# A change to a kernel

A Trainium2 kernel in raw Bass. Each change is traced through the code before it is run; then its result is given, and at the end why.

## The inputs

From the reference program:

~~~python
kernel_name = 'mk_gnn_preln_d1_gnn_r8_00ccca'
_drawn_inputs = setup_inputs
def setup_inputs(seed: int=0):
    np.random.seed(seed)
    _w = jnp.asarray
    def _rec_inputs():
        import jax
        import jax.numpy as jnp
        _gk = jax.random.key(seed)
        x = -0.0003713 + 1 * jax.random.normal(jax.random.fold_in(_gk, 1), (6250, 256), jnp.float32)
        _s = jax.random.randint(jax.random.fold_in(_gk, 2), (50000,), 0, 6250, jnp.int32)
        _d = jax.random.randint(jax.random.fold_in(_gk, 3), (50000,), 0, 6250, jnp.int32)
        _loop = jnp.arange(6250, dtype=jnp.int32)
        src = jnp.concatenate([_s, _d, _loop])
        dst = jnp.concatenate([_d, _s, _loop])
        _o = jnp.argsort(dst, stable=True)
        src = src[_o]
        dst = dst[_o]
        edge_attr_64 = -9.77346e-05 + 0.999888 * jax.random.normal(jax.random.fold_in(_gk, 12), (106250, 64), jnp.float32)
        return (x, src, dst, edge_attr_64)
    x, src, dst, edge_attr_64 = _rec_inputs()
    def _L0_gnn_setup():
        import jax, jax.numpy as jnp
        import numpy as np
        ALPHA = 0.2
        key = jax.random.key(seed)
        ks = jax.random.split(key, 6)
        N, E, F_IN, F_OUT, E_DIM = (6250, 100000, 256, 256, 64)
        h = jax.random.normal(ks[0], (N, F_IN), dtype=jnp.float32)
        e_feat = jax.random.normal(ks[1], (E, E_DIM), dtype=jnp.float32)
        W = jax.random.normal(ks[2], (F_OUT, F_IN), dtype=jnp.float32) * (1.0 / np.sqrt(F_IN))
        A = jax.random.normal(ks[3], (1, 2 * F_OUT + E_DIM), dtype=jnp.float32) * 0.05
        src = jax.random.randint(ks[4], (E,), 0, N, dtype=jnp.int32)
        dst = jax.random.randint(ks[5], (E,), 0, N, dtype=jnp.int32)
        return {'h': h, 'e_feat': e_feat, 'W': W, 'A': A, 'src': src, 'dst': dst}
    _L0_gnn_all = _L0_gnn_setup()
    _L0_gnn_in = {k: v for k, v in _L0_gnn_all.items() if k in ('W', 'A')}
    del _L0_gnn_all
    return {'x': x, 'src': src, 'dst': dst, 'edge_attr_64': edge_attr_64, 'L0_gnn_W': _L0_gnn_in['W'], 'L0_gnn_A': _L0_gnn_in['A']}
def setup_inputs(seed=0):
    import zlib
    import numpy as np
    out = dict(_drawn_inputs(seed))
    spreads = {}
    factors = {}
    for name, (base, spread) in spreads.items():
        noise = np.random.default_rng([zlib.crc32(name.encode()), seed]).standard_normal(out[name].shape)
        drawn = base * np.exp(spread * noise) if base else spread * noise
        out[name] = jnp.asarray(drawn.astype(out[name].dtype))
    for name, factor in factors.items():
        out[name] = (out[name] * factor).astype(out[name].dtype)
    return out
~~~

## The kernel

This version passes the check below. Parts that the changes do not touch are left out, as marked.

~~~python
from contextlib import ExitStack
import concourse.bass as bass
from concourse import mybir
from concourse.alu_op_type import AluOpType as ALU
ACT = mybir.ActivationFunctionType
F32 = mybir.dt.float32
BF16 = mybir.dt.bfloat16
I32 = mybir.dt.int32
I16 = mybir.dt.int16
AX = mybir.AxisListType
SLOPE = 0.2
EPS = 1e-5
# ... lines 13 to 19 stand in the diff
    return dict(in_=table, in_offset=bass.IndirectOffsetOnAxis(ap=index_column, axis=0), out_offset=None)
class Step:
    def __init__(self, c, i=None):
        self.c, self.i = c, i
    def times(self, m, add=0):
        rest = m * self.c + add
        if self.i is None:
            return rest
        assert rest >= 0, "a wait's value stays above zero"
        return UNROLL * m * self.i + rest
    def turns(self, n, d=0):
        rest = (self.c + d) // n
        return rest if self.i is None else UNROLL // n * self.i + rest
    def plus(self, d):
        return Step(self.c + d, self.i)
def wait(engine, semaphore, value):
    if not isinstance(value, int) or value > 0:
        engine.wait_ge(semaphore, value)
def gnn_kernel(nc, x, src, dst, edge_attr, W, A, out):
    N, F = x.shape
    E, FE = edge_attr.shape
    WN = CH = 125
    NW, NC = N // WN, E // CH
    assert N == NW * WN and E == NC * CH and F == 256
    KF = F // 128
    ONE, S, ROW = F, F + 1, F + 2
# ... lines 46 to 51 left out
    assert ON_PE == 2 * NP
    ST = F + 3
    G = NC // NW
    NB = NW + 1
    FRONT = 192
    PADDED = FRONT + CH * (NB * G - 2) + CH + HALO
# ... lines 58 to 71 stand in the diff
        def sb(name, shape, dt, where=top):
            return where.enter_context(nc.sbuf_tensor(name, shape, dt))
        def ps(name, shape, where=top):
            return where.enter_context(nc.psum_tensor(name, shape, F32))
        def sem(name, where=top):
            return where.enter_context(nc.semaphore(name))
# ... lines 78 to 83 left out
        rel_all = sb("rel_all", [CH, NB * G], F32)
        flag = sb("flag", [1, 1], I32)
        ae_bc = sb("ae_bc", [WN, FE], F32)
        WT = sb("WT", [128, KF, F], F32)
        ident = sb("ident", [128, 128], F32)
        with ExitStack() as ctx:
# ... lines 90 to 92 left out
            a_col = sb("a_col", [128, 2 * KF], F32, ctx)
            a_rep = sb("a_rep", [128, 2 * KF, WN], F32, ctx)
            ones = sb("ones", [128, WN], F32, ctx)
            uv_col = sb("uv_col", [128, KF, 2], F32, ctx)
# ... lines 97 to 104 left out
            rest = sb("rest", [WN, 2, NW], F32, ctx)
            rows = sb("rows", [RB, 2, 10, CH], I32, ctx)
            rows_f = sb("rows_f", [RB, 2, 10, CH], F32, ctx)
            first_node = sb("first_node", [CH, NB, G], I32, ctx)
# ... lines 109 to 115 stand in the diff
            line16 = sb("line16", [CH, EP], I16, ctx)
            rise = sb("rise", [CH, 2, EP], F32, ctx)
            low = sb("low", [CH, 6], F32, ctx)
            bad = sb("bad", [CH, 8], F32, ctx)
            bad_row = sb("bad_row", [1, 2], F32, ctx)
            turn_ps = ps("turn_ps", [128, NP + 1, 512], ctx)
            dots_ps = ps("dots_ps", [WN, ON_PE, 2], ctx)
            wt_ps = ps("wt_ps", [128, KF * F], ctx)
            uv_bc_ps = ps("uv_bc_ps", [WN, 2, F], ctx)
            small_ps = ps("small_ps", [128, 512], ctx)
            uv_ps = small_ps[:, 0:2 * KF]
# ... lines 127 to 161 left out
            pads_made = sem("pads_made", ctx)
            pads_out = sem("pads_out", ctx)
# ... lines 164 to 177 left out
            with nc.Block() as block:
                @block.sync
                def _(sp):
# ... lines 181 to 190 left out
                    for p, n in ((0, FRONT_P), (FRONT_P, CH - 1 - FRONT_P)):
                        sp.dma_start(line[p:p + n, :], bass.AP(tensor=dst.tensor, offset=dst.offset + EP * p,
                                                               ap=[[EP, n], [1, EP + HALO]])).then_inc(line_in, 16)
                    sp.dma_start(line[CH - 1:CH, 0:EP], dst[E - EP:E].rearrange("(p k) -> p k", p=1)).then_inc(line_in, 16)
                    line_of = lambda a: a.rearrange("(p k) -> p k", p=CH)
# ... lines 196 to 213 stand in the diff
                    for p, n in ((0, FRONT_P), (FRONT_P, WN - FRONT_P)):
                        sp.dma_start(table_tiles[p:p + n, NW - NT:NW - NT + ON_PE, :],
                                     hs[p:p + n, (NS - 1) % NH, 0:ON_PE, :]).then_inc(last_out, 16)
                    sp.wait_ge(line16_out, 16)
                    sp.wait_ge(last_out, 32)
                @block.gpsimd
                def _(pool):
                    nc.gpsimd.memset(ident[:], 0.0).then_inc(ident_made, 1)
                    pool.wait_ge(ident_made, 1)
# ... lines 223 to 229 stand in the diff
                    nc.gpsimd.iota(first_node[:], pattern=[[WN, NB], [0, G]], base=0,
                                   channel_multiplier=0).then_inc(iotas, 1)
                    nc.gpsimd.iota(node_i[:], pattern=[[WN, NW + 3]], base=-WN, channel_multiplier=1).then_inc(iotas, 1)
                    nc.gpsimd.iota(iota_i[:], pattern=[[1, 3 * WN]], base=-WN, channel_multiplier=0).then_inc(iotas, 1)
# ... lines 234 to 236 left out
                    for s in range(2):
                        pool.wait_ge(rows_in[s], 32)
                        nc.gpsimd.tensor_copy(rows_f[:, s], rows[:, s]).then_inc(rows_cast[s], 1)
                    def one(k):
                        h = k.c % NH
                        for j, (t0, t1, ready, value) in enumerate((
                                (0, ON_PE, s_kept, k.times(1, 1)),
                                (ON_PE, NT, dots_made, k.times(2 * ON_DVE, 2 * ON_DVE)))):
                            if k.c == NS - 1 and ready is s_kept:
# ... lines 246 to 264 left out
                def _(pe):
                    pe.wait_ge(ident_made, 2)
                    pe.wait_ge(weights_in, 48)
                    for f in range(KF):
                        for c in range(KF):
                            mm = nc.tensor.matmul(uv_ps[:, 2 * f:2 * f + 2], w_sb[:, c, 128 * f:128 * f + 128],
                                                  a_col[:, c::KF], start=(c == 0), stop=(c == KF - 1))
                    mm.then_inc(uv_summed, 1)
                    for s in range(2):
                        pe.wait_ge(a_rep_made, KF * (s + 1))
                        for c in range(KF):
                            mm = nc.tensor.matmul(uv_bc_ps[:, s, :], a_rep[:, KF * s + c, :], w_sb[:, c, :],
                                                  start=(c == 0), stop=(c == KF - 1))
                    mm.then_inc(uv_bc_summed, 1)
                    for a in range(KF):
                        for b in range(KF):
                            at = 128 * (KF * a + b)
                            mm = nc.tensor.transpose(wt_ps[:, at:at + 128], w_sb[:, b, 128 * a:128 * a + 128], ident[:])
                    mm.then_inc(wt_turned, 1)
                    def turn(k, q):
                        wait(pe, h_made, k.times(NT, 2 * q + 2))
                        for t in range(2):
                            for f in range(KF):
                                at = WN * (KF * t + f)
                                mm = nc.tensor.transpose(turn_ps[:, q, at:at + WN],
                                                         hs[:, k.c % NH, 2 * q + t, 128 * f:128 * f + 128],
                                                         ident[0:WN, 0:WN])
                        mm.then_inc(h_turned, 1)
                    def dots(k, q):
# ... lines 294 to 296 left out
                        for t in range(2):
                            for f in range(KF):
                                mm = nc.tensor.matmul(dots_ps[:, 2 * q + t, :], hT[:, q, t, f, :], uv_col[:, f, :],
                                                      start=(f == 0), stop=(f == KF - 1))
                        if q == NP - 1:
                            mm.then_inc(dots_done, 1)
                    pe.wait_ge(uv_kept, 1)
                    def turn_rows():
                        pe.wait_ge(wt_kept, 1)
                        pe.wait_ge(uv_bc_kept, 1)
                        for q in range(4):
                            pe.wait_ge(rows_cast[q // 2], 1)
                            for b in range(5):
                                mm = nc.tensor.transpose(turned_rows[q][0:CH, RB * b:RB * b + RB],
                                                         rows_f[:, q // 2, 5 * (q % 2) + b, :], ident[0:RB, 0:RB])
                            mm.then_inc(rows_turned, 1)
# ... lines 313 to 324 left out
                    nc.tensor.transpose(bad_ps, bad[:, 6:7], ident[0:CH, 0:CH]).then_inc(bad_turned, 1)
                @block.scalar
                def _(act):
                    act.dma_start(w_sb[:], W.rearrange("(c p) i -> p c i", p=128)).then_inc(weights_in, 16)
                    act.dma_start(a_col[:], A[0, 0:2 * F].rearrange("(c p) -> p c", p=128), allow_slow_non_contiguous=True).then_inc(weights_in, 16)
                    act.dma_start(ae_bc[:], A[0, 2 * F:2 * F + FE].partition_broadcast(WN)).then_inc(weights_in, 16)
                    for s, listed in ((0, src_rows), (1, dst_rows)):
                        for p, n in ((0, RB_P), (RB_P, RB - RB_P)):
                            act.dma_start(rows[p:p + n, s], listed[p:p + n]).then_inc(rows_in[s], 16)
# ... lines 334 to 336 left out
                    def relu(k, j):
                        h = k.c % 2
                        if j == 0:
                            wait(act, shift_made, k.times(1, 1))
                            for part in range(2):
                                wait(act, table_out[k.c % NH][part], 16 * (k.c // NH))
# ... lines 343 to 345 left out
                    def move(k, q):
                        wait(act, h_turned, k.times(NP, q + 1))
                        nc.scalar.copy(hT[:, q].rearrange("p t f n -> p (t f n)"),
                                       turn_ps[:, q, 0:2 * KF * WN]).then_inc(hT_kept, 1)
                    def one(k):
# ... lines 351 to 363 left out
                        nc.scalar.copy(hs[:, k.c % NH, 0:ON_PE, S], dots_ps[:, :, 0]).then_inc(s_kept, 1)
                        nc.scalar.copy(d_all[:, bass.ds(k.times(NT), ON_PE)], dots_ps[:, :, 1]).then_inc(dots_free, 1)
# ... lines 366 to 374 left out
                    nc.scalar.copy(WT[:].rearrange("p a f -> p (a f)"), wt_ps[:]).then_inc(wt_kept, 1)
# ... lines 376 to 382 left out
                def _(dve):
                    links = 9
                    def dot(k, j, s):
# ... lines 386 to 390 left out
                        nc.vector.tensor_tensor_reduce(junk[:, s, :], hs[:, k.c % NH, ON_PE + j, 0:F], uv_bc[:, s, :],
                                                       1.0, 0.0, ALU.mult, ALU.add, kept).then_inc(dots_made, 1)
                    def edges():
# ... lines 394 to 410 left out
                        for n, (m, a) in enumerate(((-1, -WN), (-1, 0), (1, 1 - WN), (1, 1 - 2 * WN), (-1, 0), (-1, 1))):
                            nc.vector.tensor_scalar(bad[:, n:n + 1], low[:, n:n + 1], float(m), float(a), ALU.mult,
                                                    ALU.add).then_inc(lows, 1)
                        dve.wait_ge(lows, 12)
                        nc.vector.tensor_reduce(bad[:, 6:7], bad[:, 0:6], AX.X, ALU.max).then_inc(bads, 3)
                    def normal(k, dots_of=None):
# ... lines 417 to 420 left out
                        for j in range(NT):
                            if j % GRP == 0:
                                wait(dve, x_in[h][j // GRP], 32 * k.turns(2, 2))
# ... lines 424 to 443 left out
                        nc.vector.tensor_scalar(nt["var"][:], nt["sq_all"][:], 1.0 / F, EPS, ALU.mult,
                                                ALU.add).then_inc(var_made, 1)
# ... lines 446 to 462 left out
                        nc.vector.scalar_tensor_tensor(out=shift[:, h], in0=nt["sum"][:], scalar=-0.5,
                                                       in1=rstd[:, h], op0=ALU.mult,
                                                       op1=ALU.mult).then_inc(shift_made, 1)
                        assert n[0] == links
                    nc.vector.memset(line[96:CH, EP:EP + HALO], PAD_NODE).then_inc(line_set, 1)
# ... lines 468 to 507 left out
        sorted_path(nc, shared)
        general_path(nc, shared)
def sorted_path(nc, g):
# ... lines 511 to 517 stand in the diff
        "WN", "CH", "NW", "NC", "NB", "G", "F", "FE", "KF", "ROW", "S", "FRONT"))
    GE = G * CH
    WIDE = CH + 2 * HALO
    LEFT, RIGHT = SHARED + 1, SHARED - 1
    chunk_list = ([(-1, G - RIGHT + b) for b in range(RIGHT)] + [(0, b) for b in range(G)]
                  + [(1, b) for b in range(LEFT)])
    PER_WINDOW = len(chunk_list)
    parts = [range(0, 6), range(6, 12), range(12, 17), range(17, 22), range(22, PER_WINDOW)]
    EARLY = 4
    assert RIGHT + G == 22
    def in_window(w, n):
        kb, b = chunk_list[n]
        if w.i is not None:
            return True
        return 0 <= G * (w.c + kb) - 1 + b < NC
    with ExitStack() as ctx:
        def sb(name, shape, dt):
            return ctx.enter_context(nc.sbuf_tensor(name, shape, dt))
        def ps(name, shape):
            return ctx.enter_context(nc.psum_tensor(name, shape, F32))
        def sem(name):
            return ctx.enter_context(nc.semaphore(name))
        FULL = 128
        rows = sb("gathered_rows", [FULL, UNROLL, G, ROW], F32)
        index = sb("index", [FULL, UNROLL, G], I32)
# ... lines 543 to 550 stand in the diff
        d_dst = sb("d_dst", [CH, G], F32)
# ... lines 552 to 558 stand in the diff
        both = sb("both", [CH, 2, G], F32)
        leaky = sb("leaky", [CH, 2, G], F32)
        below = sb("below", [CH, G], F32)
        ex = sb("ex", [CH, 2, G], F32)
# ... lines 563 to 565 left out
        agg = sb("agg", [WN, F], F32)
        aggT = sb("aggT", [128, KF, WN], F32)
        o = sb("o", [WN, 2, F], F32)
        acc = ps("acc", [WN, 2, 512])
# ... lines 570 to 577 stand in the diff
        index_cleared = sem("index_cleared")
        gathered = [sem(f"gathered{s}") for s in range(UNROLL)]
# ... lines 580 to 597 stand in the diff
        ex_made = sem("ex_made")
        rel_kept = sem("rel_kept")
        wts_made = sem("wts_made")
        wts_used = sem("wts_used")
        den_made = sem("den_made")
        agg_made = sem("agg_made")
        agg_turned = sem("agg_turned")
        aggT_kept = sem("aggT_kept")
        z_made = sem("z_made")
        o_made = sem("o_made")
# ... lines 608 to 610 left out
        def steps(engine, one):
            turns = (NW - 2) // UNROLL - 1
            for c in range(UNROLL):
# ... lines 614 to 619 left out
        def has(k, d, n):
            return k.i is not None or 0 <= k.c + d < n
# ... lines 622 to 627 left out
        with nc.Block() as block:
            @block.sync
            def _(sp):
                def load(k):
                    h = k.c % 2
                    edges = k.times(GE)
                    wait(sp, prepared, k.times(1, -1))
                    if has(k, 0, NW):
                        for p, n in ((0, FRONT_P), (FRONT_P, CH - FRONT_P)):
                            sp.dma_start(ef[p:p + n, h], edge_attr[bass.ds(edges, GE), :].rearrange(
                                "(g p) c -> p g c", p=CH)[p:p + n]).then_inc(loaded[h], 16)
                    sp.dma_start(dst_bc[:, h], dst16_pad[bass.ds(edges, GE)].partition_broadcast(128)
                                 ).then_inc(loaded[h], 16)
                    sp.dma_start(dst_wide[:, h], wide_rows(dst_pad, k)).then_inc(loaded[h], 16)
                def wide_rows(padded, k):
                    at = padded[bass.ds(k.times(GE, FRONT - CH - HALO), (G - 1) * CH + WIDE)]
                    return bass.AP(tensor=at.tensor, offset=at.offset, ap=[[CH, G], [1, WIDE]])
                def one(k):
# ... lines 646 to 657 stand in the diff
                        for p, n in ((0, FRONT_P), (FRONT_P, WN - FRONT_P)):
                            sp.dma_start(out[bass.ds(w.times(WN, p), n), :], o[p:p + n, h]).then_inc(stored[h], 16)
                def body():
                    load(Step(0))
                    load(Step(1))
# ... lines 663 to 667 left out
            def _(pool):
                def one(k):
                    s = k.c % UNROLL
                    if not has(k, 0, NW):
# ... lines 672 to 675 left out
                    for j in range(G):
                        pool.indirect_dma_start(out=rows[:, s, j, :],
                                                **on_row(table, index[:, s, j:j + 1])).then_inc(gathered[s], 16)
                def body():
                    nc.gpsimd.memset(index[:], 0).then_inc(index_cleared, 1)
                    pool.sem_inc(slot_free, UNROLL)
# ... lines 682 to 684 left out
            def _(pe):
                def targets(k):
                    h = k.c % 2
                    wait(pe, is_dst_made, k.times(1, 1))
                    wait(pe, d_kept, k.times(1, -1))
                    here = [b for b in range(G) if k.i is not None or k.c < 2 or G * k.c - 1 + b < NC]
                    for b in here:
                        hot = [(is_dst[:, CH * b:CH * b + CH], 1)]
# ... lines 693 to 697 left out
                        for n, (one_hot, w) in enumerate(hot):
                            mm = nc.tensor.matmul(d_ps[:, h, 3 * b:3 * b + 3], one_hot, d3_now[:, h, w, :],
                                                  start=(n == 0), stop=(n == len(hot) - 1))
                    mm.then_inc(d_summed, 1)
                def sums(w, part):
                    mine = [n for n in parts[part] if in_window(w, n)]
                    if mine:
                        wait(pe, wts_made, w.times(5, part))
                    first = next(n for n in range(PER_WINDOW) if in_window(w, n))
                    last = max(n for n in range(PER_WINDOW) if in_window(w, n))
                    for n in mine:
                        kb, b = chunk_list[n]
                        chunk = G * (w.c + kb) - 1 + b
                        mm = nc.tensor.matmul(acc[:, w.c % 2, 0:F + 1], wts[:, n, :],
                                              rows[0:CH, chunk // G % UNROLL, chunk % G, 0:F + 1],
                                              start=(n == first), stop=(n == last))
                    if mine:
                        mm.then_inc(wts_used, 1)
# ... lines 716 to 760 stand in the diff
                if_sorted(pe, body)
            @block.scalar
            def _(act):
                def indices(k):
                    nc.scalar.copy(index[0:CH, k.c % UNROLL, :], src_all[:, bass.ds(k.times(G), G)]).then_inc(index_made, 1)
                def one(k):
# ... lines 767 to 779 stand in the diff
                        nc.scalar.mul(agg[:], acc[:, h, 0:F], den[:, 1:2]).then_inc(agg_made, 1)
                        wait(act, agg_turned, k.times(1, -1))
                        wait(act, z_made, k.times(1, -2))
                        nc.scalar.copy(aggT[:].rearrange("p k n -> p (k n)"),
                                       aggT_ps[:].rearrange("p k n -> p (k n)")).then_inc(aggT_kept, 1)
                    if has(k, 0, NB):
                        wait(act, below_made, k.times(1, 1))
                        nc.scalar.activation(ex[:, h, :], below[:], ACT.Exp).then_inc(ex_made, 1)
                def body():
                    act.wait_ge(index_cleared, 1)
                    indices(Step(0))
                    indices(Step(1))
                    steps(act, one)
# ... lines 793 to 799 stand in the diff
                        dve.wait_ge(loaded[h], 16 * n_loads * k.turns(2, 2))
                    else:
                        dve.wait_ge(loaded[h], 16 * (n_loads * k.turns(2) + 2))
                    wait(dve, d_summed, k.times(1))
                    for to, of, w in ((slice(0, GE), slice(0, GE), 1),
                                      (slice(GE, GE + LEFT * CH), slice(0, LEFT * CH), 0),
                                      (slice(GE + LEFT * CH, None), slice(GE - RIGHT * CH, GE), 2)):
# ... lines 807 to 822 stand in the diff
                    dve.sem_inc(prepared, 1)
                def weights(w, part):
                    mine = [n for n in parts[part] if in_window(w, n)]
                    if not mine:
                        return
                    wait(dve, wts_used, w.times(5, part - 5) if w.i is not None or w.c else 0)
                    for n in mine:
                        kb, b = chunk_list[n]
                        h = (w.c + kb) % 2
                        at = WN * (1 - kb)
                        ins = nc.vector.tensor_scalar(wts[:, n, :], iota[:, at:at + WN], rel[:, h, b:b + 1],
                                                      ex[:, h, b:b + 1], ALU.is_equal, ALU.mult)
# ... lines 835 to 872 stand in the diff
                        dve.wait_ge(leaky_made, k.times(1, 1))
                        nc.vector.tensor_tensor(below[:], leaky[:, 0], leaky[:, 1], ALU.subtract).then_inc(below_made, 1)
                        dve.wait_ge(ex_made, k.times(1, 1))
# ... lines 876 to 893 stand in the diff
def general_path(nc, g):
    x_all, d_all, ae_bc, WT, ident, flag = (g[k] for k in ("x_all", "d_all", "ae_bc", "WT", "ident", "flag"))
    table, state, src, dst, edge_attr, out = (g[k] for k in ("table", "state", "src", "dst", "edge_attr", "out"))
    S, WN, CH, NW, NC, F, FE, KF, ROW, ST, N = (g[k] for k in ("S", "WN", "CH", "NW", "NC", "F", "FE", "KF", "ROW", "ST", "N"))
    DEN, MAX, DCOL = F, F + 1, F + 2
    with ExitStack() as ctx:
        def sb(name, shape, dt):
            return ctx.enter_context(nc.sbuf_tensor(name, shape, dt))
        def ps(name, shape):
            return ctx.enter_context(nc.psum_tensor(name, shape, F32))
        def sem(name):
            return ctx.enter_context(nc.semaphore(name))
# ... lines 906 to 910 left out
        ef = sb("g_ef", [CH, FE], F32)
# ... lines 912 to 919 left out
        row = sb("row", [CH, 2, CH], F32)
# ... lines 921 to 930 left out
        agg = sb("g_agg", [WN, F], F32)
        aggT = sb("g_aggT", [128, KF, WN], F32)
        ob = sb("g_ob", [WN, F], F32)
        aggT_ps = ps("g_aggT_ps", [128, KF, WN])
        z_ps = ps("g_z_ps", [WN, F])
# ... lines 936 to 938 left out
        gathered = sem("g_gathered")
# ... lines 940 to 950 left out
        agg_made = sem("g_agg_made")
        agg_turned = sem("g_agg_turned")
        aggT_kept = sem("g_aggT_kept")
        z_made = sem("g_z_made")
# ... lines 955 to 965 left out
        with nc.Block() as block:
            @block.sync
            def _(sp):
                def body():
# ... lines 970 to 975 left out
                    def load(c):
                        sp.dma_start(si[:], src[bass.ds(CH * c, CH)].rearrange("(p a) -> p a", a=1)).then_inc(loaded, 16)
                        sp.dma_start(di[:], dst[bass.ds(CH * c, CH)].rearrange("(p a) -> p a", a=1)).then_inc(loaded, 16)
                        sp.dma_start(ef[:], edge_attr[bass.ds(CH * c, CH), :]).then_inc(loaded, 16)
# ... lines 980 to 986 left out
                    with sp.Fori(0, NW) as w:
                        sp.wait_ge(ob_made, w + 1)
                        sp.dma_start(st[:], state[bass.ds(WN * w, WN), :]).then_inc(state_in, 16)
                        sp.wait_ge(ob_made, w + 2)
                        sp.dma_start(out[bass.ds(WN * w, WN), :], ob[:]).then_inc(stored, 16)
# ... lines 992 to 994 left out
            def _(pool):
                def body():
# ... lines 997 to 1001 left out
                    with pool.Fori(0, NC) as c:
                        pool.wait_ge(loaded, 48 * c + 48)
                        pool.sem_inc(pool_at, 1)
                        pool.indirect_dma_start(out=hg[:], **on_row(table, si[:])).then_inc(gathered, 16)
                        pool.indirect_dma_start(out=sg[:], **on_row(state, di[:])).then_inc(gathered, 16)
# ... lines 1007 to 1013 left out
            def _(pe):
                def body():
                    with pe.Fori(0, NC) as c:
                        pe.wait_ge(rep_made, 2 * c + 2)
                        for s in range(2):
                            mm = nc.tensor.transpose(row_ps[:, s, :], rep[:, s, :], ident[0:CH, 0:CH])
                        mm.then_inc(rows_turned, 1)
                        pe.wait_ge(wt_made, c + 1)
                        nc.tensor.matmul(sum_ps[:], wt[:], hg[:, 0:F + 1], start=True, stop=True).then_inc(summed, 1)
                    with pe.Fori(0, NW) as w:
                        pe.wait_ge(agg_made, w + 1)
                        for k in range(KF):
                            mm = nc.tensor.transpose(aggT_ps[:, k, :], agg[:, 128 * k:128 * k + 128], ident[0:WN, 0:WN])
                        mm.then_inc(agg_turned, 1)
                        pe.wait_ge(aggT_kept, w + 1)
                        for k in range(KF):
                            mm = nc.tensor.matmul(z_ps[:], aggT[:, k, :], WT[:, k, :], start=(k == 0), stop=(k == KF - 1))
                        mm.then_inc(z_made, 1)
                if_unsorted(pe, body)
            @block.scalar
            def _(act):
                def body():
# ... lines 1036 to 1038 left out
                    with act.Fori(0, NW) as w:
                        act.wait_ge(agg_turned, w + 1)
                        nc.scalar.copy(aggT[:].rearrange("p k n -> p (k n)"),
                                       aggT_ps[:].rearrange("p k n -> p (k n)")).then_inc(aggT_kept, 1)
                if_unsorted(act, body)
            @block.vector
            def _(dve):
                def body():
# ... lines 1047 to 1049 left out
                    nc.vector.memset(first[:, :, MAX], -BIG).then_inc(v, 1)
                    dve.wait_ge(v, 3)
                    dve.wait_ge(made, 2)
                    with dve.Fori(0, 5) as b:
                        dve.wait_ge(first_out, 16 * b + 16)
                        nc.vector.tensor_copy(first[:, :, DCOL], d_all[:, bass.ds(10 * b, 10)]).then_inc(first_ready, 1)
                    with dve.Fori(0, NC) as c:
# ... lines 1057 to 1061 left out
                        dstf, ee, r, lg, l, mx, m_new, twice = (col[:, i:i + 1] for i in range(8))
                        dve.wait_ge(loaded, 48 * c + 48)
                        dve.wait_ge(gathered, 32 * c + 32)
# ... lines 1065 to 1070 left out
                        nc.vector.tensor_scalar(rep[:, 0, :], ones[:], dstf, None, ALU.mult).then_inc(rep_made, 1)
# ... lines 1072 to 1121 left out
~~~

## The check

Each version is built for the chip and then run in the instruction-level simulator with its race detector on. The run must end, and the outputs must be finite and agree with the reference within bounds. A version can fail by a data race, a semaphore race, a deadlock, NaN or inf, wrong values, a read of memory that it has not written, or a refusal by the build. The simulator fills memory that was never written with NaN and refuses most reads of bytes that still belong to an earlier tile.

## Change 1, to the kernel above

~~~diff
--- before.py
+++ after.py
@@ -13,7 +13,7 @@
 BIG = 2.0 ** 100
 TINY = 1e-30
 UNROLL = 4
-HALO = 64
+HALO = 61
 SHARED = 6
 PAD_NODE = 10 ** 6
 def on_row(table, index_column):
@@ -58,14 +58,13 @@
     BACK = PADDED - FRONT - E
     BACK_ROWS = next(r for r in (16, 15, 14, 13, 12, 11, 10, 9, 8) if BACK % r == 0 and BACK // r + FRONT // 16 <= 256)
     EP = E // CH
-    assert FRONT >= CH + HALO
+    assert FRONT >= CH + HALO and CH - HALO == 64
     src_rows = src.rearrange("(b c p) -> c b p", b=10, p=CH)
     dst_rows = dst.rearrange("(b c p) -> c b p", b=10, p=CH)
     RB = NC // 10
     RB_P = RB // 16 * 16
     dst_pad = nc.dram_tensor("dst_pad", (PADDED,), I32).ap()
     dst16_pad = nc.dram_tensor("dst16_pad", (NB * G * CH,), I16).ap()
-    r_pad = nc.dram_tensor("r_pad", (PADDED,), F32).ap()
     table = nc.dram_tensor("node_table", (N, ROW), F32).ap()
     state = nc.dram_tensor("node_state", (N, ST), F32).ap()
     with ExitStack() as top:
@@ -109,7 +108,6 @@
             node_i = sb("node_i", [WN, NW + 3], I32, ctx)
             iota_i = sb("iota_i", [CH, 3 * WN], I32, ctx)
             pad_i = sb("pad_i", [16, 256], I32, ctx)
-            pad_f = sb("pad_f", [16, 256], F32, ctx)
             pad_16 = sb("pad_16", [G, CH], I16, ctx)
             line = sb("line", [CH, EP + HALO], I32, ctx)
             line_f = sb("line_f", [CH, EP + HALO], F32, ctx)
@@ -196,18 +194,16 @@
                     back = lambda a: a[FRONT + E:PADDED].rearrange("(p k) -> p k", p=BACK_ROWS)
                     front = lambda a: a[0:FRONT].rearrange("(p k) -> p k", p=16)
                     sp.dma_start(line_of(dst_pad[FRONT:FRONT + E]), line_of(dst)).then_inc(pads_out, 16)
-                    sp.wait_ge(pads_made, 4)
+                    sp.wait_ge(pads_made, 3)
                     fc, bc = FRONT // 16, BACK // BACK_ROWS
                     sp.dma_start(front(dst_pad), pad_i[:, 0:fc]).then_inc(pads_out, 16)
                     sp.dma_start(back(dst_pad), pad_i[0:BACK_ROWS, fc:fc + bc]).then_inc(pads_out, 16)
-                    sp.dma_start(front(r_pad), pad_f[:, 0:fc]).then_inc(pads_out, 16)
-                    sp.dma_start(back(r_pad), pad_f[0:BACK_ROWS, 0:bc]).then_inc(pads_out, 16)
                     sp.dma_start(dst16_pad[0:CH].rearrange("(p k) -> p k", p=1), pad_16[0:1, :]).then_inc(pads_out, 16)
                     sp.dma_start(dst16_pad[CH + E:].rearrange("(p k) -> p k", k=CH), pad_16[1:G, :]).then_inc(pads_out, 16)
                     load(2)
                     for k in range(3, NS):
                         load(k)
-                    sp.wait_ge(pads_out, 16 * 7)
+                    sp.wait_ge(pads_out, 16 * 5)
                     sp.wait_ge(line16_made, 1)
                     sp.dma_start(line_of(dst16_pad[CH:CH + E]), line16[:]).then_inc(line16_out, 16)
                     sp.wait_ge(s_kept, NS)
@@ -223,7 +219,6 @@
                     nc.gpsimd.affine_select(out=ident[:], in_=ident[:], compare_op=ALU.not_equal, fill=1.0, base=0,
                                             pattern=[[-1, 128]], channel_multiplier=1).then_inc(ident_made, 1)
                     nc.gpsimd.memset(pad_i[:], PAD_NODE).then_inc(iotas, 1)
-                    nc.gpsimd.memset(pad_f[:], 0.0).then_inc(pads_made, 1)
                     nc.gpsimd.memset(pad_16[:], -1).then_inc(pads_made, 1)
                     pool.wait_ge(iotas, 1)
                     nc.gpsimd.memset(pad_i[:, 0:FRONT // 16], -PAD_NODE).then_inc(pads_made, 2)
@@ -511,7 +506,7 @@
     x_all, d3, node_id, iota, ae_bc, WT, ident = (g[k] for k in (
         "x_all", "d3", "node_id", "iota", "ae_bc", "WT", "ident"))
     src_all, rel_all, flag = (g[k] for k in ("src_all", "rel_all", "flag"))
-    table, dst_pad, dst16_pad, r_pad = (g[k] for k in ("table", "dst_pad", "dst16_pad", "r_pad"))
+    table, dst_pad, dst16_pad = (g[k] for k in ("table", "dst_pad", "dst16_pad"))
     FRONT_P = g["FRONT_P"]
     edge_attr, out = (g[k] for k in ("edge_attr", "out"))
     WN, CH, NW, NC, NB, G, F, FE, KF, ROW, S, FRONT = (g[k] for k in (
@@ -543,8 +538,7 @@
         ef = sb("ef", [CH, 2, G, FE], F32)
         ef_a = sb("ef_a", [CH, G, FE], F32)
         ee = sb("ee", [CH, 2, G], F32)
-        r = sb("r", [CH, 2, G], F32)
-        r_row = sb("r_row", [G, 2, CH], F32)
+        r = sb("r", [CH, 2, G + 2], F32)
         dst_bc = sb("dst_bc", [128, 2, GE], I16)
         is_dst = sb("is_dst", [WN, GE + (LEFT + RIGHT) * CH], BF16)
         d3_now = sb("d3_now", [WN, 2, 3, 3], BF16)
@@ -552,7 +546,6 @@
         dst_wide = sb("dst_wide", [G, 2, WIDE], I32)
         fall = sb("fall", [G, WIDE - 1], F32)
         cut = sb("cut", [G, 2, WIDE - 1], F32)
-        r_wide = sb("r_wide", [G, 2, WIDE], F32)
         fwd = sb("fwd", [G, WIDE], F32)
         bwd = sb("bwd", [G, WIDE], F32)
         top = sb("top", [G, CH], F32)
@@ -570,8 +563,10 @@
         z_ps = ps("z_ps", [WN, F])
         aggT_ps = ps("aggT_ps", [128, KF, WN])
         d_ps = ps("d_ps", [CH, 2, 512])
-        r_ps = ps("r_ps", [G, CH])
-        both_ps = ps("both_ps", [CH, 2, G])
+        turn_bank = ps("turn_bank", [CH, 512])
+        wide_ps = turn_bank[0:G, 0:WIDE]
+        top_ps = turn_bank[:, 256:256 + G]
+        ae_ps = ps("ae_ps", [CH, FE])
         loaded = [sem(f"loaded{h}") for h in range(2)]
         prepared = sem("prepared")
         index_made = sem("index_made")
@@ -580,18 +575,19 @@
         slot_free = sem("slot_free")
         ef_a_made = sem("ef_a_made")
         ee_made = sem("ee_made")
+        ae_kept = sem("ae_kept")
+        r_cleared = sem("r_cleared")
         r_made = sem("r_made")
-        r_turned = sem("r_turned")
-        r_row_made = sem("r_row_made")
-        r_out = [sem(f"r_out{h}") for h in range(2)]
-        r_wide_in = [sem(f"r_wide_in{h}") for h in range(2)]
+        r_passed = sem("r_passed")
+        wide_turned = sem("wide_turned")
         is_dst_made = sem("is_dst_made")
         d_summed = sem("d_summed")
         d_kept = sem("d_kept")
         fall_made = sem("fall_made")
         scanned = sem("scanned")
         top_made = sem("top_made")
-        both_turned = sem("both_turned")
+        top_turned = sem("top_turned")
+        near_made = sem("near_made")
         both_made = sem("both_made")
         leaky_made = sem("leaky_made")
         below_made = sem("below_made")
@@ -646,12 +642,6 @@
                     h = k.c % 2
                     if has(k, 2, NB):
                         load(k.plus(2))
-                    if has(k, 0, NB):
-                        wait(sp, both_turned, k.times(1, -1))
-                        wait(sp, r_out[h], 16 * k.turns(2, 2) if has(k, 0, NW) else 0)
-                        if not has(k, 0, NW):
-                            sp.wait_ge(r_out[1 - h], 16 * k.turns(2, 1))
-                        sp.dma_start(r_wide[:, h], wide_rows(r_pad, k)).then_inc(r_wide_in[h], 16)
                     if has(k, -2, NW):
                         w = k.plus(-2)
                         wait(sp, o_made, k.times(1, -1))
@@ -716,45 +706,55 @@
                     if part == 0 and mine:
                         pe.wait_ge(wts_used, w.times(5, 0))
                         pe.sem_inc(slot_free, 1)
+                def wide(k):
+                    h = k.c % 2
+                    if has(k, 0, NW):
+                        wait(pe, r_made, k.times(1, 1))
+                    wait(pe, r_passed, k.times(1))
+                    wait(pe, both_made, k.times(1))
+                    nc.tensor.transpose(wide_ps[:, 0:HALO], r[64:CH, h, 0:G], ident[64:CH, 64:CH])
+                    nc.tensor.transpose(wide_ps[:, HALO:HALO + CH], r[:, h, 1:G + 1], ident[0:CH, 0:CH])
+                    nc.tensor.transpose(wide_ps[:, HALO + CH:WIDE], r[0:HALO, h, 2:G + 2],
+                                        ident[0:HALO, 0:HALO]).then_inc(wide_turned, 1)
+                def turn_agg(k):
+                    wait(pe, agg_made, k.times(1, 1))
+                    wait(pe, aggT_kept, k.times(1))
+                    for c in range(KF):
+                        mm = nc.tensor.transpose(aggT_ps[:, c, :], agg[:, 128 * c:128 * c + 128], ident[0:WN, 0:WN])
+                    mm.then_inc(agg_turned, 1)
+                def outer(k):
+                    wait(pe, aggT_kept, k.times(1, 1))
+                    wait(pe, o_made, k.times(1))
+                    for c in range(KF):
+                        mm = nc.tensor.matmul(z_ps[:], aggT[:, c, :], WT[:, c, :], start=(c == 0), stop=(c == KF - 1))
+                    mm.then_inc(z_made, 1)
                 def one(k):
                     w = k.plus(-1)
-                    if has(k, 0, NW):
-                        wait(pe, r_made, k.times(1, 1))
-                        wait(pe, r_row_made, k.times(1))
-                        nc.tensor.transpose(r_ps[:], r[:, k.c % 2, :], ident[0:CH, 0:CH]).then_inc(r_turned, 1)
+                    last = k.i is None and k.c == NB - 1
+                    if last:
+                        wide(k)
                     if has(k, -1, NW):
                         wait(pe, agg_made, k.times(1, -2))
                         sums(w, 0)
+                        sums(w, 1)
                     if has(k, -2, NW):
-                        wait(pe, agg_made, k.times(1, -1))
-                        wait(pe, aggT_kept, k.times(1, -2))
-                        for c in range(KF):
-                            mm = nc.tensor.transpose(aggT_ps[:, c, :], agg[:, 128 * c:128 * c + 128],
-                                                     ident[0:WN, 0:WN])
-                        mm.then_inc(agg_turned, 1)
+                        turn_agg(k.plus(-2))
                     if has(k, -1, NW):
-                        sums(w, 1)
+                        sums(w, 2)
+                    if has(k, -2, NW):
+                        outer(k.plus(-2))
+                    if has(k, 0, NB) and not last:
+                        wide(k)
+                    if has(k, -1, NW):
+                        sums(w, 3)
                     if has(k, 0, NB):
                         wait(pe, top_made, k.times(1, 1))
-                        wait(pe, both_made, k.times(1))
                         pe.sem_inc(pe_at, 1)
-                        nc.tensor.transpose(both_ps[:, 0, :], r_wide[:, k.c % 2, HALO:HALO + CH], ident[0:G, 0:G])
-                        nc.tensor.transpose(both_ps[:, 1, :], top[:], ident[0:G, 0:G]).then_inc(both_turned, 1)
-                    if has(k, -2, NW):
-                        wait(pe, aggT_kept, k.times(1, -1))
-                        wait(pe, o_made, k.times(1, -2))
-                        for c in range(KF):
-                            mm = nc.tensor.matmul(z_ps[:], aggT[:, c, :], WT[:, c, :], start=(c == 0),
-                                                  stop=(c == KF - 1))
-                        mm.then_inc(z_made, 1)
+                        nc.tensor.transpose(top_ps, top[:], ident[0:G, 0:G]).then_inc(top_turned, 1)
                     if has(k, 1, NB):
                         targets(k.plus(1))
-                    late = 2 if k.i is not None or k.c < NB - 2 else 3
-                    if has(k, -1, NW) and late == 3:
-                        sums(w, 2)
                     if has(k, -1, NW):
-                        for part in range(late, 5):
-                            sums(w, part)
+                        sums(w, 4)
                 def body():
                     targets(Step(0))
                     steps(pe, one)
@@ -767,13 +767,6 @@
                     h = k.c % 2
                     if has(k, 2, NW):
                         indices(k.plus(2))
-                    if has(k, 0, NW):
-                        wait(act, r_turned, k.times(1, 1))
-                        wait(act, r_out[h], 16 * k.turns(2))
-                        nc.scalar.copy(r_row[:, h, :], r_ps[:]).then_inc(r_row_made, 1)
-                        wait(act, r_row_made, k.times(1, 1))
-                        act.dma_start(r_pad[bass.ds(k.times(GE, FRONT), GE)].rearrange("(g p) -> g p", p=CH),
-                                      r_row[:, h, :]).then_inc(r_out[h], 16)
                     if has(k, -2, NW):
                         wait(act, den_made, k.times(2, -2))
                         wait(act, agg_turned, k.times(1, -2))
@@ -793,7 +786,7 @@
                 if_sorted(act, body)
             @block.vector
             def _(dve):
-                def prepare(k):
+                def hot(k):
                     h = k.c % 2
                     n_loads = 4
                     if has(k, 0, NW):
@@ -807,16 +800,17 @@
                         nc.vector.tensor_scalar(is_dst[:, to], dst_bc[0:WN, h, of],
                                                 node_id[:, bass.ds(k.times(1, w), 1)], None, ALU.is_equal)
                     nc.vector.tensor_copy(d3_now[:, h], d3[:, bass.ds(k.times(1), 3), :]).then_inc(is_dst_made, 1)
+                def edge_terms(k):
+                    h = k.c % 2
                     wait(dve, fall_made, k.times(2))
                     nc.vector.tensor_tensor(fall[:], dst_wide[:, h, 0:WIDE - 1], dst_wide[:, h, 1:WIDE],
                                             ALU.subtract).then_inc(fall_made, 1)
+                    if has(k, 0, NW):
+                        nc.vector.tensor_tensor(ef_a[:], ef[:, h], ae_ps[:].unsqueeze(1).broadcast_to([CH, G, FE]),
+                                                ALU.mult).then_inc(ef_a_made, 1)
                     dve.wait_ge(fall_made, k.times(2, 1))
                     nc.vector.tensor_scalar(cut[:, h, :], fall[:], BIG, None, ALU.mult).then_inc(fall_made, 1)
-                def edge_terms(k):
-                    h = k.c % 2
                     if has(k, 0, NW):
-                        nc.vector.tensor_tensor(ef_a[:], ef[:, h], ae_bc[:].unsqueeze(1).broadcast_to([CH, G, FE]),
-                                                ALU.mult).then_inc(ef_a_made, 1)
                         dve.wait_ge(ef_a_made, k.times(1, 1))
                         nc.vector.tensor_reduce(ee[:, h, :], ef_a[:], AX.X, ALU.add).then_inc(ee_made, 1)
                     dve.wait_ge(fall_made, k.times(2, 2))
@@ -835,38 +829,42 @@
                     ins.then_inc(wts_made, 1)
                 def one(k):
                     h = k.c % 2
-                    if has(k, 0, NW):
-                        s = k.c % UNROLL
-                        dve.wait_ge(gathered[s], 16 * G * k.turns(UNROLL, UNROLL))
-                        dve.wait_ge(ee_made, k.times(1, 1))
-                        nc.vector.tensor_tensor(r[:, h, :], rows[0:CH, s, :, S], ee[:, h, :], ALU.add).then_inc(r_made, 1)
                     if has(k, -2, NW):
                         dve.wait_ge(wts_used, k.times(5, -6))
                         nc.vector.tensor_scalar(den[:, 0:1], acc[:, h, F:F + 1], TINY, None, ALU.max).then_inc(den_made, 1)
                         dve.wait_ge(den_made, k.times(2, -3))
                         nc.vector.reciprocal(den[:, 1:2], den[:, 0:1]).then_inc(den_made, 1)
-                    if has(k, 1, NB):
-                        prepare(k.plus(1))
                     if has(k, 0, NB):
                         dve.wait_ge(d_summed, k.times(1, 1))
                         nc.vector.tensor_reduce(d_dst[:], d_ps[:, h, 0:3 * G].rearrange("p (g c) -> p g c", c=3), AX.X, ALU.add).then_inc(d_kept, 1)
                         wait(dve, wts_made, k.times(5, -2))
                         nc.vector.tensor_copy(rel[:, h, :], rel_all[:, bass.ds(k.times(G), G)]).then_inc(rel_kept, 1)
+                    if has(k, 1, NB):
+                        hot(k.plus(1))
+                    if has(k, 0, NW):
+                        s = k.c % UNROLL
+                        dve.wait_ge(gathered[s], 16 * G * k.turns(UNROLL, UNROLL))
+                        dve.wait_ge(ee_made, k.times(1, 1))
+                        nc.vector.tensor_tensor(r[:, h, 2:G + 2], rows[0:CH, s, :, S], ee[:, h, :],
+                                                ALU.add).then_inc(r_made, 1)
+                        dve.wait_ge(r_made, k.times(1, 1))
+                        nc.vector.tensor_copy(r[:, 1 - h, 0:2], r[:, h, G:G + 2]).then_inc(r_passed, 1)
                     if has(k, 0, NB):
-                        dve.wait_ge(r_wide_in[h], 16 * k.turns(2, 2))
-                        dve.wait_ge(fall_made, k.times(2, 2))
+                        wait(dve, r_passed, k.times(1))
+                        dve.wait_ge(d_kept, k.times(1, 1))
+                        nc.vector.tensor_tensor(both[:, 0, :], r[:, h, 1:G + 1], d_dst[:], ALU.add).then_inc(near_made, 1)
+                        dve.wait_ge(wide_turned, k.times(1, 1))
                         nc.vector.tensor_tensor_scan(fwd[:, 1:HALO + CH], cut[:, h, 0:HALO + CH - 1],
-                                                     r_wide[:, h, 1:HALO + CH], -BIG, ALU.add, ALU.max)
+                                                     wide_ps[:, 1:HALO + CH], -BIG, ALU.add, ALU.max)
                         nc.vector.tensor_tensor_scan(bwd[:, WIDE - 2:HALO - 1:-1], cut[:, h, WIDE - 2:HALO - 1:-1],
-                                                     r_wide[:, h, WIDE - 2:HALO - 1:-1], -BIG, ALU.add,
+                                                     wide_ps[:, WIDE - 2:HALO - 1:-1], -BIG, ALU.add,
                                                      ALU.max).then_inc(scanned, 1)
                         dve.wait_ge(scanned, k.times(1, 1))
                         nc.vector.tensor_tensor(top[:], fwd[:, HALO:HALO + CH], bwd[:, HALO:HALO + CH],
                                                 ALU.max).then_inc(top_made, 1)
-                        dve.wait_ge(both_turned, k.times(1, 1))
-                        dve.wait_ge(d_kept, k.times(1, 1))
-                        nc.vector.tensor_tensor(both[:], both_ps[:], d_dst[:].unsqueeze(1).broadcast_to([CH, 2, G]),
-                                                ALU.add).then_inc(both_made, 1)
+                        dve.wait_ge(top_turned, k.times(1, 1))
+                        nc.vector.tensor_tensor(both[:, 1, :], top_ps, d_dst[:], ALU.add).then_inc(both_made, 1)
+                        dve.wait_ge(near_made, k.times(1, 1))
                         dve.wait_ge(both_made, k.times(1, 1))
                         nc.vector.scalar_tensor_tensor(out=leaky[:], in0=both[:], scalar=SLOPE, in1=both[:],
                                                        op0=ALU.mult, op1=ALU.max).then_inc(leaky_made, 1)
@@ -876,18 +874,22 @@
                         dve.wait_ge(rel_kept, k.times(1, 1))
                     if has(k, -1, NW):
                         weights(k.plus(-1), EARLY)
+                    if has(k, 0, NW):
+                        for part in range(EARLY):
+                            weights(k, part)
                     if has(k, -2, NW):
                         dve.wait_ge(z_made, k.times(1, -1))
                         wait(dve, stored[h], 32 * k.turns(2, -2))
                         nc.vector.tensor_tensor(o[:, h, :], z_ps[:], x_all[:, bass.ds(k.times(1, -2), 1), :]
                                                 .rearrange("p a f -> p (a f)"), ALU.add).then_inc(o_made, 1)
-                    if has(k, 0, NW):
-                        for part in range(EARLY):
-                            weights(k, part)
                     if has(k, 1, NB):
                         edge_terms(k.plus(1))
                 def body():
-                    prepare(Step(0))
+                    nc.vector.tensor_copy(ae_ps[:], ae_bc[:]).then_inc(ae_kept, 1)
+                    nc.vector.memset(r[:], 0.0).then_inc(r_cleared, 1)
+                    dve.wait_ge(ae_kept, 1)
+                    dve.wait_ge(r_cleared, 1)
+                    hot(Step(0))
                     edge_terms(Step(0))
                     steps(dve, one)
                 if_sorted(dve, body)
~~~

### Trace

1. Hunks in order.
 - `HALO` goes from 64 to 61, with the added assert `CH - HALO == 64`. `r_pad`, `pad_f`, their DMAs and their memset go. `pads_made` is waited at 3 and `pads_out` at 80.
 - `r` becomes `[CH, 2, G + 2]`; `r_row` and `r_wide` go.
 - PSUM: `r_ps` and `both_ps` go; `turn_bank` (with views `wide_ps`, `top_ps`) and `ae_ps` come. Semaphores change to match.
 - SP loses the `r_wide` load. PE gets `wide`, `turn_agg`, `outer` and a new order. ACT loses the `r_row` copy and store.
 - DVE splits `prepare` into `hot` plus a longer `edge_terms`, and reorders `one`.

2. Constants. N=6250, E=106250, CH=WN=125, so NW=50, NC=850, G=17, NB=51, EP=850.
 - WIDE=125+122=247. PADDED=192+125*865+125+61=108503 and BACK=2061.
 - 16 down to 10 do not divide 2061; 9 does, giving 229, and 229+12=241 fits 256.
 - `pad_i[0:9, 12:241]` therefore has the right shape. FRONT=192 covers 186.
 - The last `wide_rows` (k=50) starts at 6+106250=106256 and spans 16*125+247=2247, ending exactly at 108503.

3. Setup counts. `pad_16` gives 1 and the `pad_i` front memset gives 2, so `pads_made` reaches 3. The five remaining printed DMAs give 80 on `pads_out`. Uses of HALO inside the left-out sortedness test are not visible. In-degree is about 17 on average, so runs near 60 are not expected.

4. Does the transposed window hold the right edges? `r[:, h, 2:G + 2]` holds chunks 17k..17k+16, and columns 0 and 1 hold chunks 17k-2 and 17k-1.
 - The copy `r[:, 1 - h, 0:2]` from `r[:, h, G:G + 2]` supplies those two for the next step.
 - Row g of `dst_wide` is centred on chunk 17k-1+g, which is column g+1. Its left halo is the last 61 edges of column g, partitions 64..124; its right halo is the first 61 of column g+2.
 - Output columns 0:61, 61:186 and 186:247 fill `wide_ps` completely.

5. Ends. At k=0 columns 0 and 1 are zero by `memset(r[:], 0.0)`, and PE sees it through `r_made`, which follows DVE's `r_cleared` wait. At k=50 nothing new is gathered, so columns 2.. of half 0 still hold step 48. Could these stale values leak into a real maximum? Row 0 is chunk 849 and its right neighbour is PAD_NODE, so `fall` there is negative, `cut` is hugely negative, and the backward scan discards the stale value. Padding rows stay finite.

6. Operands of the transposes. The first reads `r[64:CH, h, 0:G]` against `ident[64:CH, 64:CH]`: 61 rows from partition 64 on both sides, a legal row start. Output is at partition 0, fp32.
 - The Trainium skill's PSUM page warns that TensorE writes from different row tiles into one bank collide. Do the first (rows 64..124) and third (rows 0..60) overlap in time?
 - The second stands between them and uses rows 0..124, sharing row groups with both, and the TensorE page has matmuls start and complete in program order. `top`'s transpose and the next `wide` have full-height matmuls between them.

7. PSUM space and banks: acc 2, z 1, aggT 1, d 2, turn_bank 1, ae 1, eight in all, as before. `ae_ps` is written and read by DVE only, with `ae_kept` awaited. Each changed DVE instruction has at most one PSUM tensor: `ae_ps` with `ef`, `wide_ps` with `cut`, `top_ps` with `d_dst`. All start at partition 0.

8. Can PE write `turn_bank` while DVE reads it? `wide(k)` waits `both_made` at k, which follows the scans and the `top_ps` read of k-1. `top`'s transpose waits `top_made` at k+1, after `scanned`. DVE reads `top_ps` only after `top_turned`.

9. Hazards on `r`. `r[:, 1 - h, 0:2]` is overwritten at k after DVE in step k-1 waited `wide_turned` at k and `near_made` at k; columns 2.. of a half have the same cover. `wide(k)` waits `r_made` k+1 and `r_passed` k; for k=50 `r_passed` reaches 50. `both` and `d_dst` are reused only after `leaky_made`, `near_made` and `both_made` of the previous step.

10. Waits lost with the removed blocks. ACT no longer waits `r_turned`; does `indices(k+2)` still come after gather k-2, which reads the same index slot? ACT in step k-1 waits `below_made` at k, which DVE raises after its own wait on `gathered` for k-1, and earlier for k-2. The order survives. The removed scan wait on `fall_made` is covered by the one ending `edge_terms(k)`, before `prepared`.

11. `edge_terms`: `ef_a` is rewritten for k+1 after step k waited `ee_made` at k+1. `fall` waits 2k, then counts to 2k+1 and 2k+2. `cut` alternates halves and is rewritten after `scanned`. `hot(k+1)` waits `d_summed` at k+1, so `is_dst` is free.

12. Deadlock, middle step k=10. PE `sums(9,0)` and `sums(9,1)` need weights made in DVE step 9. `turn_agg(8)` needs `agg_made` 9, from ACT after DVE's opening `den`, which needs `wts_used` 44, reached by `sums(8,4)` in PE step 9.
 - `outer(8)` needs `o_made` 8, from DVE step 9. `wide(10)` needs `r_made` 11, and DVE before it needs `targets(10)` and `sums(8,4)` from PE step 9, loads and gathers.
 - `top_made` needs only `wide_turned`; `targets(11)` needs `hot(11)`, before `r`. `sums(9,4)` needs weights that follow `ex_made`; ACT's copy before it needs `agg_turned`, already issued.
 - DVE `weights(10, 0..3)` need `sums(9, 0..3)`, all before `top` on PE. No cycle.

13. Last steps. At k=50 `wide` comes first and needs only `both_made` 50 and `r_passed` 50. At k=51 `den` waits 255-6=249; window 0 has no part 0, so the total is 4+49*5=249. `outer(49)` waits `o_made` 49, met in step 50.
 - `weights(k, part)` now before `o` still follows `ex_made` and `rel_kept`. `rel` is rewritten after `wts_made` 5k-2.
 - `z_ps` and `aggT_ps` keep their `o_made` and `aggT_kept` guards with equal numbers.

14. Weighing. No printed line yields a fault. The riskiest access is the three-part write of `turn_bank` under DVE's scans, closed by `wait(pe, both_made, k.times(1))`, with the full-height middle transpose separating the two row tiles. Left-out lines (`steps`, the sortedness test) carry the remaining risk. The forecast is a pass.

Verdict before the run: it passes the check (chance of passing: 85 in 100).

### Result

The version failed with a data race.

~~~text
PsumBankConflict: PSUM bank conflict (core 0): PE WRITE(turn_bank) and the earlier PE WRITE(turn_bank) both use PSUM bank 6, partitions 0-31, and nothing orders them: the earlier instruction is PE instruction #183 and engine PE is only synchronized with PE instructions through #182. PSUM collision: two Tensor Engine matmuls from different row tiles (stationary operands at SBUF partitions 64 and 0, tiling mode 64x128) write the same PSUM bank quadrant (partitions 0-16 and 0-16) without ordering. The PE array runs different row tiles of one tiling mode concurrently; on trn2 this is NRT error 1004 (PSUM_COLLISION) at 4 or more fp32 columns per matmul and silently wrong sums at 1-2 columns.
Prior Instruction I-1674 :  PE Matmult wait:S[r_made]>=1 out=[dt.float32@turn_bank_set:[[512, 17], [1, 61]]] in=[dt.float32@ident_set+8256:[[128, 61], [1, 61]], dt.float32@r_set+2432:[[38, 61], [1, 17]]] start_tensor_calc=True stop_tensor_calc=True is_transpose=True tile_size=(64, 32) tile_position=(64, 0) 
Current Instruction I-1676 :  PE Matmult out=[dt.float32@turn_bank_set+186:[[512, 17], [1, 61]]] in=[dt.float32@ident_set:[[128, 61], [1, 61]], dt.float32@r_set+2:[[38, 61], [1, 17]]] start_tensor_calc=True stop_tensor_calc=True is_transpose=True tile_size=(64, 32) tile_position=(0, 0)  update:S[wide_turned]++1
~~~

## Trying a fix

The message sets the third transpose of `wide`, I-1676, against the first, I-1674, PE instruction #183; PE is synchronized only through #182. The first has `r[64:CH, h, 0:G]` stationary at partition 64, the third `r[0:HALO, h, 2:G + 2]` at 0. Both write partitions 0-16 of `turn_bank`, bank 6, from different row tiles. The change set this off by cutting one window into three outputs of one bank, with the first and the third from different row tiles. For the check, the full-height transpose between them gives only queue order, contrary to step 6. A repair must make the third wait for the first's completion. A semaphore raised by the first does so and keeps the layout; `wide_turned` must keep its one count per step for DVE. Between `wide` and `top`'s transpose, `top_made` and `both_made` already supply such waits.

~~~diff
--- before.py
+++ after.py
@@ -580,4 +580,5 @@
         r_made = sem("r_made")
         r_passed = sem("r_passed")
+        left_turned = sem("left_turned")
         wide_turned = sem("wide_turned")
         is_dst_made = sem("is_dst_made")
@@ -713,6 +714,8 @@
                     wait(pe, r_passed, k.times(1))
                     wait(pe, both_made, k.times(1))
-                    nc.tensor.transpose(wide_ps[:, 0:HALO], r[64:CH, h, 0:G], ident[64:CH, 64:CH])
+                    nc.tensor.transpose(wide_ps[:, 0:HALO], r[64:CH, h, 0:G],
+                                        ident[64:CH, 64:CH]).then_inc(left_turned, 1)
                     nc.tensor.transpose(wide_ps[:, HALO:HALO + CH], r[:, h, 1:G + 1], ident[0:CH, 0:CH])
+                    wait(pe, left_turned, k.times(1, 1))
                     nc.tensor.transpose(wide_ps[:, HALO + CH:WIDE], r[0:HALO, h, 2:G + 2],
                                         ident[0:HALO, 0:HALO]).then_inc(wide_turned, 1)
~~~

`wide` runs once per step from 0 to 50, so `left_turned` stands at k+1 once step k's first transpose completes, and the third cannot start earlier. The wait depends only on an instruction already issued on PE, so no cycle arises. One more semaphore brings the number back to that of the passing version. The remaining risk is a second fault behind this early stop, in later steps or left-out lines; a pass stays likely. Chance of passing: 84 in 100.

The patched version passed the check.

The run confirms that a wait on `left_turned` between the first and third transposes satisfies the check; the patched version was not run on a chip. The patch cures the fault. "A repair must make the third wait" is too strong: a full-height matmul of `r[:, h, 0:G]` with `ident[0:CH, 64:CH]` would leave no row tile at partition 64, though no run tried it.

## Why change 1 failed

The deciding rule, from the message and the Trainium skill's PSUM page: row tiles of one tiling mode may run concurrently, so software must order their writes to one bank quadrant. Before the change, the printed transposes into `r_ps` and `both_ps` all started at partition 0.

On a chip the skill page measured error 1004 for such pairs at four or more columns; whether the full-height transpose in between prevents overlap is not run.

The trace in hindsight. Step 6 raised the right question and closed it wrongly: "The second stands between them and uses rows 0..124, sharing row groups with both, and the TensorE page has matmuls start and complete in program order." Start order and completion order do not exclude overlap. The same page describes row tiles running concurrently, with starts about 4 ns apart. It was assumed, without a stated rule, that a full-height matmul in between acts as a barrier. In the failing version `then_inc(wide_turned, 1)` stands only on the last transpose; the patched version adds an increment on the first and a wait before the last.

Step 14 repeats the assumption ("with the full-height middle transpose separating the two row tiles"), so its "No printed line yields a fault" is false; `wait(pe, both_made, k.times(1))` orders PE only after DVE, not the three writes of one `wide` among themselves. The recounts in steps 2, 7 and 13 hold: 108503, 2061, eight banks, 249.

To carry over. When a change makes matmul or transpose operands start in different row tiles of one tiling mode (here at partitions 64 and 0), check that the two row tiles do not write the same PSUM bank quadrant without a semaphore wait, direct or through another engine, or an explicit drain that orders them; queue order, even with a full-height matmul in between, did not count as ordering here.
